# A change to a kernel

A Trainium2 kernel in raw Bass. Each change is traced through the code before it is run; then its result is given, and at the end why.

## The inputs

The reference program's inputs, by name, type and shape:

~~~text
x: float32 [16, 256, 512]
ctx_2048: float32 [16, 256, 512]
L0_attn_qkv_w: float32 [3072, 512]
L0_attn_qkv_b: float32 [3072]
L0_attn_out_w: float32 [512, 2048]
L0_attn_out_b: float32 [512]
L0_attn_sinks: float32 [32]
L0_xattn_ssm_kernel: float32 [32, 512]
L0_xattn_D: float32 [32]
L0_ffn_factors: float32 [8, 512, 512]
L0_ffn_bias: float32 [512]
~~~

## The kernel

This version passes the check below. Parts that the changes do not touch are left out, as marked.

~~~python
import math
from collections import namedtuple
from contextlib import ExitStack
import numpy as np
import concourse.bass as bass
from concourse import mybir
F32 = mybir.dt.float32
I32 = mybir.dt.int32
F32R = mybir.dt.float32r
ALU = mybir.AluOpType
ACT = mybir.ActivationFunctionType
AX = mybir.AxisListType
P = 128
B, T, D = 16, 256, 512
NT = T // P
KD = D // P
HD = 64
NKV, QM = 8, 4
NH = NKV * QM
GS = NKV // 2
NU = QM + 2
NO = GS * QM // 2
SM_SCALE = 1.0 / math.sqrt(HD)
MASKED = 1.0e30
EPS = 1e-5
SK = P + T
CH, CD = 32, 8
RANK = 8
NPAIR = CD * (CD + 1) // 2
BG = 8
ALONE = 6
NBG = B // BG
NY = BG * NPAIR
PADW = P + D
TW = CH * PADW // P
Programs = namedtuple("Programs", "sync tensor scalar gpsimd vector")
def rope_tables():
    theta, scaling, alpha, beta, icl = 150000.0, 32.0, 1.0, 32.0, 256
    half = HD // 2
    freq = theta ** (np.arange(0, HD, 2, dtype=np.float32) / HD)
    conc = 0.1 * math.log(scaling) + 1.0
    low = half * math.log(icl / (beta * 2 * math.pi)) / math.log(theta)
    high = half * math.log(icl / (alpha * 2 * math.pi)) / math.log(theta)
    ramp = np.clip((np.arange(half, dtype=np.float32) - low) / (high - low), 0.0, 1.0)
    mask = 1.0 - ramp
    inv = 1.0 / (scaling * freq) * (1.0 - mask) + 1.0 / freq * mask
# ... lines 47 to 49 left out
    cos, sin = np.tile(cos.T, (GS, 1)), np.tile(sin.T, (GS, 1))
    key = np.stack([cos, -sin, sin], axis=1)
    return np.ascontiguousarray(np.stack([-SM_SCALE * key, key]).astype(np.float32))
def score_masks():
    q, k = np.arange(P)[:, None], np.arange(P)[None, :]
    later = np.where(k > q, MASKED, 0.0)
    return np.concatenate([later, np.zeros((P, P)), q > k, q <= k], axis=1).astype(np.float32)
def wait_apart(eng, passed, *waits):
    for s, v in waits:
        if not isinstance(v, int) or v > 0:
            eng.wait_ge(s, v)
    eng.sem_inc(passed, 1)
class Space:
    def __init__(self, nc, ctx):
        self.nc = nc
        self.big = 0
        self.moving = self.big + B * KD * T
        self.outer = self.moving + 8 * KD * T
        self.tables = self.outer + 3 * NO * D
        self.fsum = self.tables + 6 * T + 2 * GS * HD
        self.probs = self.fsum + KD * D
        self.pairs = self.probs + 8 * T
        words = self.pairs + 4 * NY
        ctx.enter_context(nc.sbuf_tensor("arena", [P, words], F32))
        self.base = nc.sbuf_base - 4 * words
        self.id_sb = ctx.enter_context(nc.sbuf_tensor("id_sb", [P, P], F32))
        self.queries = self.at("queries", self.big, B, KD, T)
        self.factors = self.at("factors", self.fsum, KD, D)
        self.banks = ctx.enter_context(nc.psum_tensor("banks", [P, 2 * KD, 512], F32))
    def at(self, name, first, *dims, dt=F32):
        return self.nc.alloc_sbuf_tensor_at(name, [P, *dims], dt, offset=self.base + 4 * first)
def attention_part(nc, ctx, space, conv, mix, x, wqkv, bqk, bv, wout, bout, sinks, rope, masks, ident, factors, ssm_pad,
                   dcoef, x1_dram, q2_dram, pad_dram, x1_stored, x1t_stored, qk_done, v_done, m_ready, sin_ready, v_ready,
                   qr_ready, masked, pt_masked, ot_lo, out_done, x1_ready, x1t_evac, f_in, tap_out, one_added):
    part_dram = nc.dram_tensor("x_part_rows", [B, T, D], F32).ap()
    xt_dram = nc.dram_tensor("xt_split", [B, 2, P, KD * T], F32).ap()
    def sb(name, shape, dt=F32):
        return ctx.enter_context(nc.sbuf_tensor(name, shape, dt))
    def sem(name):
        return ctx.enter_context(nc.semaphore(name))
    wh = space.at("wh", space.big, NU, KD, T, dt=F32R)
    wl = space.at("wl", space.big + NU * KD * T, NU, KD, T, dt=F32R)
    wol = space.at("wol", space.big + 2 * NU * KD * T, NO, D, dt=F32R)
    woh = space.at("woh", space.outer, NO, D, dt=F32R)
    oTh = space.at("oTh", space.outer + NO * D, 2, NO, T, dt=F32R)
    oTl = space.at("oTl", space.outer + 2 * NO * D, 2, NO, T, dt=F32R)
    xTh = space.at("xTh", space.moving, 2, KD, T, dt=F32R)
    xTl = space.at("xTl", space.moving + 2 * KD * T, 2, KD, T, dt=F32R)
    m1 = space.at("m1", space.moving + 4 * KD * T, 2, 2, T)
    m2 = space.at("m2", space.moving + 5 * KD * T, 2, 2, T)
# ... lines 100 to 105 left out
    bo_sb = sb("bo_sb", [P, D])
    sink_sb = sb("sink_sb", [P, NH])
    mask_sb = sb("mask_sb", [P, 4 * P])
    x_in = sb("x_in", [P, NT, D])
    xn = sb("xn", [P, NT, D])
    stats = sb("stats", [P, NT, 6])
    mv = sb("mv", [P, NT, 2])
    veps = sb("veps", [P, NT])
    rstd = sb("rstd", [P, NT])
    mhalf = sb("mhalf", [P, NT])
    vv = sb("vv", [P, 2, NT, GS * HD])
    pr = space.at("pr", space.probs, 4, 2, T)
    mx = sb("mx", [P, 4, 2 * NT])
    sk = sb("sk", [P, 4, 2 * NT])
    es = sb("es", [P, 4, 2 * NT])
    ac = sb("ac", [P, 4, 2 * NT])
    den = sb("den", [P, 4, 2 * NT])
    rden = sb("rden", [P, 4, 2 * NT])
    pT = sb("pT", [P, 2, 2, SK])
    xb = sb("xb", [P, NT, D])
    x1 = sb("x1", [P, NT, D])
    x1n = xn
    x1T = x_in[:].rearrange("p t d -> p (t d)").rearrange("p (c n) -> p c n", c=KD)
    st2 = sb("st2", [P, NT, 6])
    mv2 = sb("mv2", [P, NT, 2])
    ve2 = sb("ve2", [P, NT])
    rs2 = sb("rs2", [P, NT])
    taps = sb("taps", [P, TW])
    tap_h = sb("tap_h", [P, TW], F32R)
    tap_l = sb("tap_l", [P, TW], F32R)
    through = sb("through", [P, 1])
    sP = space.banks[:, 0:GS]
    wP, pP, vP, oP = [space.banks[:, GS + i] for i in range(4)]
    def flat(a):
        return a.rearrange("p a n -> p (a n)")
    first_raw = [flat(x1[:]), flat(xb[:]), pr[:, 0:2].rearrange("p s a n -> p (s a n)"),
                 pr[:, 2:4].rearrange("p s a n -> p (s a n)")]
# ... lines 143 to 186 left out
    NCONST = 4
    NM, HM = 2 * B // 2, B // 2
    NS = NU + NO // 2
    def wait(eng, s, value):
        if isinstance(value, int) and value <= 0:
            return
        eng.wait_ge(s, value)
    class Body:
        def __init__(self, m, sweep, number=None):
            self.m, self.sweep, self.number = m, sweep, number
            self.first = number == 0
            self.drain = number == NM
            self.joint = number == HM
        def here(self, p, lag):
            n = p - lag
            return not (self.first and n < 0) and not (self.drain and n >= 0)
        def window(self, p):
            return 2 * self.m + p // 4
    def bodies(body):
        for m in range(NM + 1):
            body(Body(m, 0 if m < HM else 1, m))
    def fresh(y, p):
        return y.sweep == 0 and not (y.number == HM - 1 and p >= 4)
    def x_after(y, p):
        return y.sweep == 0 and y.number != HM - 1
    def x_next(y, p, j):
        return p % 4 in (1, 2) and j == 0 and fresh(y, p)
    def late(y, lag, p):
        if y.number is None:
            return y.sweep == 1
        return 2 * y.number + p // 4 - lag >= B
    X1_AT = {2: 0, 4: 1}
    X1_LAST = {2: 0, 3: 1}
    def x1_here(y, p, j):
        tiles = X1_LAST if y.drain and p >= 4 else X1_AT
        return tiles.get(2 * (p % 4) + j) if late(y, 3, p) else None
    UNIT_AT = {0: 0, 1: 1, 3: 2, 5: 3, 6: 4, 7: 5}
    V_UNIT = 4
    def unit_of(p, j):
        return UNIT_AT.get(2 * (p % 4) + j)
    def unit_bank(y, p, n):
        return oP if y.first and p < 4 and n not in (0, V_UNIT) else wP
    def rope_index(n):
        return n if n < V_UNIT else n - 1
    RESIDUAL_AT = {3: 0, 7: 1}
    PARTS_AT = {1: [1], 2: [2, 3], 3: [4], 4: [5, 6], 5: [7], 7: [0]}
    def residual_tile(y, p, j):
        return None if y.first else RESIDUAL_AT.get(2 * (p % 4) + j)
    def parts_of(y, p, j):
        sl = 2 * (p % 4) + j
        if y.first and p < 7 or y.drain and p == 7 and j == 1:
            return []
        return PARTS_AT.get(sl, [])
# ... lines 240 to 252 left out
    def split_last(y, p, j):
        k = 2 * p + j - 1
        if y.first or y.number == 1 and k < 0:
            return []
        if k < 0:
            return split_now(Body(y.m - 1, 0, y.number - 1), 7, 1)
        return split_now(y, k // 2, k % 2)
    def placed(n, w, wo):
        if n < NU:
            return w[:, n].rearrange("p c n -> p (c n)")
        k = 2 * (n - NU)
        return wo[:, k:k + 2].rearrange("p c n -> p (c n)")
    def raw_of(i):
        if i < NS:
            b = i if i < 4 else i % 2
            return first_raw[b], raw_in[b], 16 * ((i + 2) // 2 - 1 if i >= 4 else 1)
        i -= NS
        return second_raw[i % 2], raw2_in[i % 2], 16 * (i // 2 + 1)
    def rows(a, b):
        return a[b].rearrange("(t p) d -> p t d", p=P)
    def sync(sp):
        def load_raw(i):
            gs, n = divmod(i, NS)
            dst, landed, _ = raw_of(i)
            if n < NU:
                sp.dma_start(dst.rearrange("p (c n) -> p c n", c=KD), wqkv[gs, n]).then_inc(landed, 16)
            else:
                sp.dma_start(dst.rearrange("p (c n) -> p c n", c=2), wout[gs, n - NU]).then_inc(landed, 16)
# ... lines 281 to 299 left out
        def x_save(v, s):
            sp.wait_ge(xt_lo, 2 * v + 2)
            for part, t in enumerate((xTh, xTl)):
                sp.dma_start(xt_dram[v, part], t[:, s].rearrange("p c q -> p (c q)").bitcast(F32)).then_inc(xt_saved[s], 16)
        def x_reload(y, v, s):
            wait(sp, qk_done, (QM + 1) * (v - 1))
            wait(sp, v_done, v - 1)
            sp.wait_ge(xt_saved[s], 32 * HM)
            for part, t in enumerate((xTh, xTl)):
                sp.dma_start(t[:, s].rearrange("p c q -> p (c q)").bitcast(F32), xt_dram[v - B, part]).then_inc(xt_loaded[s], 16)
        def x_load(v):
            sp.wait_ge(xn_ready, 2 * v)
            sp.dma_start(x_in[:], rows(x, v)).then_inc(x_landed, 16)
# ... lines 313 to 374 left out
        sp.dma_start(q2_dram[B - 1], x1T).then_inc(x1t_stored, 16)
    def tensor(pe):
        pe.wait_ge(id_in, 16)
        def x_transposes(v, t, bank=wP):
            pe.wait_ge(xn_ready, 2 * v + t + 1)
            if v == 1:
                pe.wait_ge(m_ready, 1)
            elif v > 1:
                pe.wait_ge(m_ready, (QM + 1) * (v - 1) + 2 + t)
            if v > 0:
                wait(pe, xt_lo, 2 * v + t)
            for c in range(KD):
                last = pe.transpose(bank[:, c * P:(c + 1) * P], xn[:, t, c * P:(c + 1) * P], id_sb[:])
            last.then_inc(xt_done, 1)
        def x1_transposes(r, t, roped, bank=wP):
            n = 2 * (r - B) + t
            pe.wait_ge(x1n_ready, n + 1)
            if roped is not None:
                pe.wait_ge(m_ready, roped)
                wait(pe, x1t_evac, n)
            for c in range(KD):
                last = pe.transpose(bank[:, c * P:(c + 1) * P], x1n[:, t, c * P:(c + 1) * P], id_sb[:])
            last.then_inc(x1t_done, 1)
# ... lines 398 to 457 left out
        def p_transposes(y, p, j):
            h = 16 * y.m + 2 * (p - 3) + j
            pe.wait_ge(pn_ready, h + 1)
            wait(pe, pt_masked, h)
            for a in range(2):
                for t in range(NT):
                    last = pe.transpose(pP[:, (2 * a + t) * P:(2 * a + t + 1) * P],
                                        pr[:, (2 * p + 2 + j) % 4, a, t * P:(t + 1) * P], id_sb[:])
            last.then_inc(pt_done, 1)
        def pv(y, u, j):
            h = 16 * y.m + 2 * u + j
            s = j % 2
            pe.wait_ge(pt_masked, h + 1)
            pe.wait_ge(v_ready, y.window(u) + 1)
            wait(pe, ot_lo, h)
            for k in range(NT):
                for a in range(2):
                    g = 2 * j + a
                    last = pe.matmul(vP[a * HD:(a + 1) * HD, k * P:T], vv[:, (u // 4) % 2, k, g * HD:(g + 1) * HD],
                                     pT[:, s, a, 2 * k * P:2 * P + k * P], start=(k == 0), stop=(k == 1))
            last.then_inc(pv_done, 1)
# ... lines 479 to 531 left out
    def scalar(act):
        def split_high(i, n):
            src, landed, count = raw_of(i)
            act.wait_ge(landed, count)
            if i >= NS and n < NU:
                if n == V_UNIT:
                    act.wait_ge(v_done, B)
                else:
                    act.wait_ge(qk_done, (QM + 1) * (B - 1) + rope_index(n) + 1)
            elif i >= NS:
                act.wait_ge(out_done, 8 * (B - 1) + 4 + n - NU + 1)
            act.copy(placed(n, wh, woh), src).then_inc(hi_done, 1)
        def x_high(v, s, t, saves, bank=wP):
            act.wait_ge(xt_done, 2 * v + t + 1)
            wait(act, qk_done, (QM + 1) * (v - 1))
            wait(act, v_done, v - 1)
            wait(act, xt_saved[s], 32 * saves)
            act.copy(xTh[:, s, :, t * P:(t + 1) * P], bank[:].rearrange("p (c n) -> p c n", c=KD)).then_inc(xt_hi, 1)
        def bent(y, p, i, bank):
            v = y.window(p)
            s = (p // 4 + i) % 2
            act.wait_ge(qk_done, (QM + 1) * v + i + 1)
            wait(act, qr_ready, (QM + 1) * v + i - 1)
            for half in range(2):
                last = act.activation(m2[:, s, 1 - half], bank[:, half * T:(half + 1) * T], ACT.Identity,
                                      bias=bqk_sb[:, y.sweep, i, half:half + 1])
            last.then_inc(bent_ready, 1)
# ... lines 559 to 571 left out
        def p_evac(y, p, j):
            h = 16 * y.m + 2 * (p - 3) + j
            act.wait_ge(pt_done, h + 1)
            wait(act, pv_done, h - 1)
            act.copy(pT[:, j, :, 0:P], pP[:].rearrange("p (a k) -> p a k", a=2)[:, :, 0:P]).then_inc(pt_evac, 1)
        def o_high(y, u, j):
            h = 16 * y.m + 2 * u + j
            c = 2 * (u % 4) + j
            act.wait_ge(pv_done, h + 1)
            wait(act, out_done, 8 * (y.window(u) - 2) + 4 + c // 2 + 1)
            act.copy(oTh[:, (u // 4) % 2, c], vP[:, 0:T]).then_inc(ot_hi, 1)
        def x1_evac(r, t, bank=wP):
            n = 2 * (r - B) + t
            act.wait_ge(x1t_done, n + 1)
            wait(act, x1t_stored, 16 * (r - B))
            act.copy(x1T[:, :, t * P:(t + 1) * P], bank[:].rearrange("p (c n) -> p c n", c=KD)).then_inc(x1t_evac, 1)
        act.dma_start(id_sb[:], ident).then_inc(id_in, 16)
        split_high(0, 0)
# ... lines 590 to 593 left out
        def body(y):
            for p in range(8):
# ... lines 596 to 616 left out
                if y.number == 1 and p == 0:
                    act.wait_ge(tap_added, 1)
                    act.copy(tap_h[:], taps[:]).then_inc(tap_hi, 1)
                if y.drain and p in (4, 6):
                    conv.first_queries(act, p // 2 - 2)
# ... lines 622 to 626 left out
    def gpsimd(pool):
        pool.memset(mhalf[:], -0.5).then_inc(mhalf_set, 1)
        pool.wait_ge(mhalf_set, 1)
        def power(src, dst, ready, done, n):
            pool.wait_ge(ready, n)
            pool.tensor_tensor(dst[:], src[:], mhalf[:], ALU.pow).then_inc(done, 1)
        def rotate(y, p, i):
# ... lines 634 to 637 left out
            if y.first and p == 0 and i == 0:
                pool.wait_ge(rope_in, 48)
            pool.tensor_tensor(m2[:, s], m2[:, s], rope_sb[:, 1 if i == 0 else 0, 1:3], ALU.mult).then_inc(sin_ready, 1)
            pool.wait_ge(sin_ready, (QM + 1) * v + i + 1)
            pool.wait_ge(m_ready, (QM + 1) * v + i + 1)
# ... lines 643 to 649 left out
        def sinks_shifted(y, p, j):
            h = 16 * y.m + 2 * (p - 2) + j
            s = (2 * p + j) % 4
            sweep = 0 if y.joint and p < 2 else y.sweep
            head = NH // 2 * sweep + GS * ((p - 2) % 4) + 2 * j
            pool.wait_ge(masked, h + 1)
            pool.tensor_tensor(sk[:, s, :].rearrange("p (a t) -> p a t", a=2), mx[:, s, :].rearrange("p (a t) -> p a t", a=2),
                               sink_sb[:, head:head + 2].unsqueeze(2).broadcast_to([P, 2, NT]), ALU.add).then_inc(sk_ready, 1)
        power(veps, rstd, ve_ready, rstd_ready, 1)
        def split_low(i, n):
            src, _, _ = raw_of(i)
            pool.wait_ge(lo_done, i)
            pool.wait_ge(hi_done, i + 1)
            pool.tensor_tensor(placed(n, wl, wol), src, placed(n, wh, woh).bitcast(F32), ALU.subtract).then_inc(lo_done, 1)
# ... lines 664 to 703 left out
    def vector(dve):
        def layernorm_stats(src, st, t, chain):
            dve.bn_stats(st[:, t, :], src[:, t, :]).then_inc(chain, 1)
        def layernorm_spread(st, mvv, ve, chain, n, ready):
            wait_apart(dve, passed, (chain, 3 * n + 2))
            for t in range(NT):
                last = dve.bn_aggr(mvv[:, t, :], st[:, t, :])
            last.then_inc(chain, 1)
            dve.wait_ge(chain, 3 * n + 3)
            dve.tensor_scalar(ve[:], mvv[:, :, 1], EPS, None, ALU.add).then_inc(ready, 1)
        def layernorm_end(dst, src, mvv, rs, done, t):
            dve.tensor_scalar(dst[:, t, :], src[:, t, :], mvv[:, t, 0:1], rs[:, t:t + 1],
                              ALU.subtract, ALU.mult).then_inc(done, 1)
        def ln1_stats(v, t):
            if t == 0:
                dve.wait_ge(x_landed, 16 * v + 16)
            layernorm_stats(x_in, stats, t, ln_chain)
            if t == NT - 1:
                layernorm_spread(stats, mv, veps, ln_chain, v, ve_ready)
        def ln1_end(v, t):
            dve.wait_ge(rstd_ready, v + 1)
            wait(dve, xt_done, 2 * v - 1 + t)
            layernorm_end(xn, x_in, mv, rstd, xn_ready, t)
        def x_low(v, s, t, bank=wP):
            dve.wait_ge(xt_hi, 2 * v + t + 1)
            dve.tensor_tensor(xTl[:, s, :, t * P:(t + 1) * P], bank[:].rearrange("p (c n) -> p c n", c=KD),
                              xTh[:, s, :, t * P:(t + 1) * P].bitcast(F32), ALU.subtract).then_inc(xt_lo, 1)
        def split_low(i, n):
            src, _, _ = raw_of(i)
            dve.wait_ge(hi_done, i + 1)
            dve.tensor_tensor(placed(n, wl, wol), src, placed(n, wh, woh).bitcast(F32), ALU.subtract).then_inc(lo_done, 1)
        def turned(y, p, i, bank):
            v = y.window(p)
            s = (p // 4 + i) % 2
            tab = rope_sb[:, 1 if i == 0 else 0]
            bias = bqk_sb[:, y.sweep, i]
            wait_apart(dve, passed, (bent_ready, (QM + 1) * v + i + 1), (qr_ready, (QM + 1) * v + i - 1))
            for half in range(2):
                last = dve.scalar_tensor_tensor(m1[:, s, half], bank[:, half * T:(half + 1) * T], bias[:, half:half + 1],
                                                tab[:, 0], ALU.add, ALU.mult)
            last.then_inc(m_ready, 1)
        def v_evac(y, p):
            v = y.window(p)
            dve.wait_ge(v_done, v + 1)
            wait(dve, pv_done, 8 * (v - 1))
            dve.tensor_tensor(vv[:, p // 4], wP[:].rearrange("p (t n) -> p t n", t=NT),
                              bv_sb[:, y.sweep].unsqueeze(1).broadcast_to([P, NT, GS * HD]), ALU.add).then_inc(v_ready, 1)
        def mask_min(y, p, j):
            h = 16 * y.m + 2 * (p - 2) + j
# ... lines 753 to 765 left out
        def divide(y, u, j):
            h = 16 * y.m + 2 * u + j
            s = (2 * u + j) % 4
            dve.wait_ge(es_ready, h + 1)
            dve.tensor_tensor(den[:, s], ac[:, s], es[:, s], ALU.add).then_inc(den_ready, 1)
            dve.wait_ge(den_ready, h + 1)
            dve.reciprocal(rden[:, s], den[:, s]).then_inc(rden_ready, 1)
            dve.wait_ge(rden_ready, h + 1)
            quarters = pr[:, s].rearrange("p a (t k) -> p (a t) k", t=NT)
            dve.tensor_tensor(quarters, quarters, rden[:, s].unsqueeze(2).broadcast_to([P, 2 * NT, P]), ALU.mult).then_inc(pn_ready, 1)
        def mask_transposed(y, p, j):
            h = 16 * y.m + 2 * (p - 3) + j
            dve.wait_ge(pt_evac, h + 1)
            wait(dve, pv_done, h - 1)
            src = pP[:].rearrange("p (a k) -> p a k", a=2)[:, :, P:2 * P]
            dve.tensor_tensor(pT[:, j, :, P:SK].rearrange("p a (u q) -> p a u q", u=2),
                              src.unsqueeze(2).broadcast_to([P, 2, 2, P]),
                              mask_sb[:, 2 * P:4 * P].rearrange("p (u q) -> p u q", u=2).unsqueeze(1).broadcast_to([P, 2, 2, P]),
                              ALU.mult).then_inc(pt_masked, 1)
        def o_low(y, u, j):
            h = 16 * y.m + 2 * u + j
            c = 2 * (u % 4) + j
            dve.wait_ge(ot_hi, h + 1)
            dve.tensor_tensor(oTl[:, (u // 4) % 2, c], vP[:, 0:T], oTh[:, (u // 4) % 2, c].bitcast(F32),
                              ALU.subtract).then_inc(ot_lo, 1)
        def residual(y, p, t):
            r = y.window(p) - 2
            old = late(y, 2, p)
            if old:
                dve.wait_ge(xb_landed, 16 * r + 16)
            else:
                dve.wait_ge(xb_ready, r + 1)
            dve.wait_ge(out_done, 8 * r + 4 * t + 4)
            wait(dve, x1_stored, 16 * r)
            dve.tensor_tensor(x1[:, t, :], oP[:], xb[:, t, :], ALU.add).then_inc(x1_ready, 1)
        def ln2_stats(r, t):
            dve.wait_ge(x1_ready, 2 * r + t + 1)
            layernorm_stats(x1, st2, t, ln2_chain)
            if t == NT - 1:
                layernorm_spread(st2, mv2, ve2, ln2_chain, r - B, ve2_ready)
        def ln2_end(r, t):
            dve.wait_ge(rs2_ready, r - B + 1)
            wait(dve, x1t_done, 2 * (r - B) - 1 + t)
            layernorm_end(x1n, x1, mv2, rs2, x1n_ready, t)
# ... lines 810 to 819 left out
        def body(y):
            for p in range(8):
                for j in range(2):
# ... lines 823 to 837 left out
                    if n is not None and not y.drain:
                        if y.first and n == V_UNIT and p < 4:
                            dve.wait_ge(c_in, 16 * NCONST)
                        if n == V_UNIT:
# ... lines 842 to 844 left out
                    if x_next(y, p, j):
                        x_low(y.window(p) + 1, (p // 4 + 1) % 2, p % 4 - 1)
                    if y.here(p, 2) and not early:
                        mask_min(y, p, j)
                    u, jj = (p - 4, 1) if j == 0 else (p - 3, 0)
# ... lines 850 to 852 left out
                    if sl in (4, 6) and x_after(y, p):
                        ln1_stats(y.window(p) + 2, (sl - 4) // 2)
                    if y.first and p == 0:
                        for t in range(NT):
                            if j == 0:
                                ln1_stats(1, t)
                            else:
                                ln1_end(1, t)
                    elif sl in (0, 1) and fresh(y, p):
                        ln1_end(y.window(p) + 1, sl)
                    if sl == 4 and late(y, 2, p):
# ... lines 864 to 866 left out
                    if sl in (1, 2) and late(y, 3, p):
                        ln2_end(y.window(p) - 3, sl - 1)
                    if y.first:
                        for i, n in split_now(y, p, j):
                            if n < NU:
                                split_low(i, n)
                if y.drain and p >= 4:
                    mix.factors_low(dve, p - 4)
        bodies(body)
        ln2_stats(2 * B - 1, 1)
        for t in range(NT):
            ln2_end(2 * B - 1, t)
    return Programs(sync, tensor, scalar, gpsimd, vector)
def conv_part(nc, ctx, space, ctx_in, pad_dram, q2_dram, x1t_stored, qk_done, v_done, m_ready, sin_ready, v_ready, qr_ready,
              masked, pt_masked, ot_lo, out_done, x1_ready, x1t_evac, tap_out, one_added, res_ready, res_placed):
    def sem(name):
        return ctx.enter_context(nc.semaphore(name))
    kk = space.at("kk", space.tables, 2, KD, 12, BG)
    tap = space.at("tap", space.tables + 2 * KD * 12 * BG, 2, D)
    kv = space.at("kv", space.moving, 2, KD, NY)
    qs = space.at("qs", space.moving + 2304, 2, KD, 12, BG)
    res = space.at("res", space.moving + 3072, 2, KD, CD * BG)
    terms = space.at("terms", space.moving + 5632, 2, KD, 5 * 8 * BG)
    tap_hi = space.at("conv_tap_hi", space.probs, 2, D, dt=F32R)
    tap_lo = space.at("conv_tap_lo", space.probs + 2 * D, 2, D, dt=F32R)
    kv_hi = space.at("kv_hi", space.pairs, 2, NY, dt=F32R)
    kv_lo = space.at("kv_lo", space.pairs + 2 * NY, 2, NY, dt=F32R)
    big = space.queries
    y = space.banks[:].rearrange("p (s c) n -> p s c n", s=2)
    conv_passed = sem("conv_passed")
    q_landed = [sem(f"q_landed{g}") for g in range(NBG)]
    kk_landed = [sem(f"kk_landed{i}") for i in range(2)]
    tap_landed = [sem(f"tap_landed{i}") for i in range(2)]
    kv_ready = sem("kv_ready")
    kv_hi_ready = sem("kv_hi_ready")
    kv_lo_ready = sem("kv_lo_ready")
    qs_ready = sem("qs_ready")
    conv_done = sem("conv_done")
    terms_ready = sem("terms_ready")
    three_added = sem("three_added")
    two_added = sem("two_added")
    NCU = NBG * CH
    NQK, NV = 2 * B * (QM + 1), 2 * B
    order = [(0, h) for h in range(ALONE)] + [(bg, h) for h in range(ALONE, CH) for bg in range(NBG)] + \
            [(1, h) for h in range(ALONE)]
    group = [g for g in range(ALONE)] + [ALONE + i // NBG for i in range(NBG * (CH - ALONE))] + \
            [CH + g for g in range(ALONE)]
    opening = [group.index(g) for g in range(CH + ALONE)]
    finished = [max(u for u in range(NCU) if order[u][0] == bg) + 1 for bg in range(NBG)]
    def where(u):
        return order[u][0], order[u][1], u % 2
    def split(u):
        return ALONE <= u < NCU - ALONE
    def taps_landed(u):
        g = group[u]
        return 16 * sum(3 if split(opening[k]) else 1 for k in range(g % 2, g + 1, 2))
    def diagonals(i, h, columns):
        return bass.AP(tensor=pad_dram.tensor, offset=(i * CH + h) * PADW, ap=[[1, P], [1, columns]])
    def wait(eng, s, value):
        if value > 0:
            eng.wait_ge(s, value)
    def projected(eng):
        eng.wait_ge(qk_done, NQK)
        eng.wait_ge(v_done, NV)
    def load_contexts(sp, u):
        bg, h, s = where(u)
        wait(sp, kv_ready, u - 1)
        sp.dma_start(kk[:, s], ctx_in[bg, h]).then_inc(kk_landed[s], 16)
    def load_taps(sp, u):
        h, g = order[u][1], group[u]
        if u != opening[g]:
            return
        if g > 1:
            sp.wait_ge(conv_done, opening[g - 1])
        whole = D - P if split(u) else D
        sp.dma_start(tap[:, g % 2, 0:whole], diagonals(0, h, whole)).then_inc(tap_landed[g % 2], 16)
        if split(u):
            for i, part in ((1, tap_hi), (2, tap_lo)):
                sp.dma_start(part[:, g % 2].bitcast(F32), diagonals(i, h, D)).then_inc(tap_landed[g % 2], 16)
    def load(sp, u):
        load_contexts(sp, u)
        load_taps(sp, u)
    def load_queries(sp, b):
        sp.wait_ge(x1t_stored, 16 * (b + 1))
        sp.dma_start(big[:, b], q2_dram[b]).then_inc(q_landed[b // BG], 16)
    def first_loads(sp):
        sp.wait_ge(tap_out, 48)
        sp.wait_ge(m_ready, NQK)
        sp.wait_ge(sin_ready, NQK)
        sp.wait_ge(v_ready, NV)
        load(sp, 0)
        load(sp, 1)
        projected(sp)
        for b in range(BG + BG // 2):
            load_queries(sp, b)
    def more_loads(sp):
        load(sp, 2)
        load_contexts(sp, 3)
    def sync(sp):
        load_taps(sp, 3)
        for u in range(4, NCU):
            load(sp, u)
            if u == 4:
                sp.wait_ge(out_done, 8 * NV)
            for b in {4: (12, 13), 5: (14,), 6: (15,)}.get(u, ()):
                load_queries(sp, b)
    def pairs(pool, u):
        s = u % 2
        pool.wait_ge(kk_landed[s], 16 * (u // 2 + 1))
        wait(pool, conv_done, u - 1)
        n = 8 * BG
        k0 = kk[:, s, :, 0:8, :].rearrange("p c i b -> p c (i b)")
        row = k0.ap[1][0]
        shifted = bass.AP(tensor=k0.tensor, offset=k0.offset, ap=[list(k0.ap[0]), [row, KD], [BG, 4], [1, n]])
        pool.tensor_tensor(kv[:, s, :, 0:4 * n].rearrange("p c (d n) -> p c d n", d=4),
                           k0.unsqueeze(2).broadcast_to([P, KD, 4, n]), shifted, ALU.mult)
        pool.tensor_tensor(kv[:, s, :, 4 * n:NY],
                           kk[:, s, :, 0:4, :].rearrange("p c i b -> p c (i b)"),
                           kk[:, s, :, 4:8, :].rearrange("p c i b -> p c (i b)"), ALU.mult).then_inc(kv_ready, 1)
    def first_pairs(pool, u):
        if u == 0:
            projected(pool)
        pairs(pool, u)
    def pairs_high(act, u):
        act.wait_ge(kv_ready, u + 1)
        act.copy(kv_hi[:, u % 2], kv[:, u % 2, 0, :]).then_inc(kv_hi_ready, 1)
    def pairs_low(pool, u):
        pool.wait_ge(kv_hi_ready, u - ALONE + 1)
        pool.tensor_tensor(kv_lo[:, u % 2], kv[:, u % 2, 0, :], kv_hi[:, u % 2].bitcast(F32),
                           ALU.subtract).then_inc(kv_lo_ready, 1)
    def last_sum(pool, u):
        n, s = CD * BG, u % 2
        pool.wait_ge(one_added, u + 1)
        wait(pool, res_placed, u - 1)
        pool.tensor_tensor(res[:, s], terms[:, s, :, n:2 * n], terms[:, s, :, 2 * n:3 * n], ALU.add).then_inc(res_ready, 1)
    def gpsimd(pool):
        for u in range(NCU):
            if u + 2 < NCU:
                pairs(pool, u + 2)
            if u > 0:
                last_sum(pool, u - 1)
            if split(u + 2):
                pairs_low(pool, u + 2)
    def last_result(pool):
        last_sum(pool, NCU - 1)
    def fetch(act, u):
        bg, h, s = where(u)
        wait_apart(act, conv_passed, (q_landed[bg], 16 * BG), (terms_ready, u - 1))
        mine = big[:, bg * BG:(bg + 1) * BG, :, :]
        act.copy(qs[:, s, :, 0:8, :], mine[:, :, :, h * CD:h * CD + 8].rearrange("p b c i -> p c i b"))
        act.copy(qs[:, s, :, 8:12, :], mine[:, :, :, h * CD:h * CD + 4].rearrange("p b c i -> p c i b")).then_inc(qs_ready, 1)
    def place(act, u):
        bg, h, s = where(u)
        wait_apart(act, conv_passed, (q_landed[bg], 16 * BG), (res_ready, u + 1))
        act.copy(big[:, bg * BG:(bg + 1) * BG, :, h * CD:h * CD + CD].rearrange("p b c i -> p c i b"),
                 res[:, s].rearrange("p c (i b) -> p c i b", i=CD)).then_inc(res_placed, 1)
    def first_queries(act, u):
        if u == 0:
            projected(act)
        fetch(act, u)
    def scalar(act):
        for u in range(NCU):
            if 1 <= u < NCU - 1:
                fetch(act, u + 1)
            if split(u + 2):
                pairs_high(act, u + 2)
            if u > 0:
                place(act, u - 1)
    def last_place(act):
        place(act, NCU - 1)
    def products(pe, u):
        s = u % 2
        k = group[u] % 2
        pe.wait_ge(tap_landed[k], taps_landed(u))
        pe.wait_ge(kv_ready, u + 1)
        if split(u):
            pe.wait_ge(kv_lo_ready, u - ALONE + 1)
        wait(pe, one_added, u - 1)
        for c in range(KD):
            if u == 1 and c == KD - 1:
                pe.wait_ge(x1_ready, 2 * NV)
            if u == 2 and c == 2:
                pe.wait_ge(x1t_evac, 2 * B)
            for d in range(c + 1):
                block = slice(d * P, (d + 1) * P)
                if c == d and split(u):
                    for n, (a, b) in enumerate([(tap_hi, kv_hi), (tap_hi, kv_lo), (tap_lo, kv_hi)]):
                        last = pe.matmul(y[:, s, c, 0:NY], a[:, k, block], b[:, s], start=(d == 0 and n == 0), stop=(n == 2))
                else:
                    last = pe.matmul(y[:, s, c, 0:NY], tap[:, k, block], kv[:, s, c - d, :],
                                     start=(d == 0), stop=(d == c))
        last.then_inc(conv_done, 1)
    def first_products(pe):
        pe.wait_ge(masked, 8 * NV)
        products(pe, 0)
    def second_products(pe):
        pe.wait_ge(x1t_evac, 2 * B - 2)
        pe.wait_ge(pt_masked, 8 * NV)
        pe.wait_ge(ot_lo, 8 * NV)
        products(pe, 1)
    def tensor(pe):
        for u in range(2, NCU):
            products(pe, u)
    def unit_terms(dve, u):
        n, s = CD * BG, u % 2
        if u == 0:
            dve.wait_ge(qr_ready, NQK)
        dve.wait_ge(qs_ready, u + 1)
        wait(dve, res_ready, u - 1)
        dve.wait_ge(conv_done, u + 1)
        yy = y[:, s, :, 0:NY]
        q0 = qs[:, s, :, 0:8, :].rearrange("p c i b -> p c (i b)")
        tt = terms[:, s]
        rows = list(tt.ap[0])
        row = [5 * n, KD]
        def at(first, *dims):
            return bass.AP(tensor=tt.tensor, offset=tt.offset + first, ap=[rows, row, *dims])
        dve.tensor_tensor(at(0, [n + BG, 4], [1, n]), yy[:, :, 0:4 * n].rearrange("p c (d n) -> p c d n", d=4),
                          q0.unsqueeze(2).broadcast_to([P, KD, 4, n]), ALU.mult)
        dve.tensor_tensor(at(4 * n + 4 * BG, [1, 4 * BG]), yy[:, :, 4 * n:NY], q0[:, :, 0:4 * BG], ALU.mult)
        dve.tensor_tensor(at(n, [n + BG, 4], [1, BG]), yy[:, :, 4 * n:NY].rearrange("p c (a b) -> p c a b", a=4),
                          qs[:, s, :, 4:8, :], ALU.mult)
        qd = qs[:, s, :, 1:2, :]
        shifted = bass.AP(tensor=qd.tensor, offset=qd.offset, ap=[list(qd.ap[0]), [12 * BG, KD], [BG, 3], [1, n]])
        dve.tensor_tensor(y[:, s, :, NY:NY + 3 * n].rearrange("p c (d n) -> p c d n", d=3),
                          yy[:, :, n:4 * n].rearrange("p c (d n) -> p c d n", d=3),
                          shifted, ALU.mult).then_inc(terms_ready, 1)
    def unit_sums(dve, u):
        n, s = CD * BG, u % 2
        tt = terms[:, s]
        dve.wait_ge(terms_ready, u + 1)
        dve.tensor_tensor(y[:, s, :, 0:3 * n], tt[:, :, 0:3 * n], y[:, s, :, NY:NY + 3 * n],
                          ALU.add).then_inc(three_added, 1)
        dve.wait_ge(three_added, u + 1)
        dve.tensor_tensor(tt[:, :, 0:2 * n], tt[:, :, 3 * n:5 * n], y[:, s, :, 0:2 * n],
                          ALU.add).then_inc(two_added, 1)
        dve.wait_ge(two_added, u + 1)
        dve.tensor_tensor(tt[:, :, 2 * n:3 * n], tt[:, :, 0:n], y[:, s, :, 2 * n:3 * n],
                          ALU.add).then_inc(one_added, 1)
    def first_sums(dve):
        unit_terms(dve, 0)
        unit_sums(dve, 0)
    def vector(dve):
        for u in range(1, NCU - 1):
            unit_terms(dve, u)
            unit_sums(dve, u)
        unit_terms(dve, NCU - 1)
    def last_sums(dve):
        unit_sums(dve, NCU - 1)
# ... lines 1116 to 1119 left out
def mix_part(nc, ctx, space, conv, x1_dram, bias, out, x1_stored, out_done, qk_done, qr_ready, f_in, one_added, res_placed):
    NV = B * NT
    def sb(name, shape):
        return ctx.enter_context(nc.sbuf_tensor(name, shape, F32))
    def sem(name):
        return ctx.enter_context(nc.semaphore(name))
# ... lines 1126 to 1165 left out
    def wait(eng, s, value):
        if value > 0:
            eng.wait_ge(s, value)
    def has(v, lag):
        return 0 <= v - lag < NV
    def factors_high(act):
        act.wait_ge(f_in, 16 * RANK)
        act.wait_ge(qk_done, 2 * B * (QM + 1))
        act.wait_ge(qr_ready, 2 * B * (QM + 1))
        for c in range(KD):
            act.copy(fh[:, c], fsum[:, c]).then_inc(f_hi, 1)
    def factors_low(dve, c):
        dve.wait_ge(f_hi, c + 1)
        dve.tensor_tensor(fl[:, c], fsum[:, c], fh[:, c].bitcast(F32), ALU.subtract).then_inc(f_lo, 1)
    def sync(sp):
        sp.wait_ge(x1_stored, 16 * 2 * B)
        sp.wait_ge(out_done, 8 * 2 * B)
        for b in range(B):
            wait(sp, x2_ready, 2 * b - 2)
            sp.dma_start(xr[:, b % 2], x1_dram[b].rearrange("(t p) d -> p t d", p=P)).then_inc(xr_landed[b % 2], 16)
            if b == 0:
                sp.dma_start(bias3[:], bias.partition_broadcast(P)).then_inc(bias_in, 16)
    def scalar(act):
        def evac(v, t):
            act.wait_ge(n_done, v + 1)
            wait(act, f_done, v - 1)
            act.copy(nTh[:, t], nP[t].rearrange("p (c n) -> p c n", c=KD)).then_inc(n_hi, 1)
        def normalise(v, t):
            act.wait_ge(shift3_ready, v + 1)
            wait(act, n_done, v - 1)
            act.activation(xn3[:, t], x2[:, t], ACT.Identity, bias=shift3[:, t:t + 1],
                           scale=rs3[:, t:t + 1]).then_inc(xn3_ready, 1)
        def store(v, t):
            act.wait_ge(fin_ready, v + 1)
            act.dma_start(rows[v], fin[:, t]).then_inc(stored[t], 16)
# ... lines 1201 to 1213 left out
    def gpsimd(pool):
        pool.memset(mhalf3[:], -0.5).then_inc(half_set, 1)
        pool.wait_ge(half_set, 1)
        pool.wait_ge(bias_in, 16)
        for v in range(NV):
            t = v % 2
            pool.wait_ge(ve3_ready, v + 1)
            pool.tensor_tensor(rs3[:, t:t + 1], ve3[:, t:t + 1], mhalf3[:, t:t + 1], ALU.pow).then_inc(rs3_ready, 1)
            pool.wait_ge(rs3_ready, v + 1)
            pool.tensor_tensor(shift3[:, t:t + 1], nmean3[:, t:t + 1], rs3[:, t:t + 1], ALU.mult).then_inc(shift3_ready, 1)
            wait(pool, fin_ready, v - 3)
            pool.tensor_tensor(x2b[:, v % 4], x2[:, t], bias3[:], ALU.add).then_inc(x2b_ready, 1)
            if v == 1:
                conv.last_result(pool)
    def tensor(pe):
        for v in range(NV + 3):
            t, b = v % 2, v // 2
            if has(v, 0):
                if v < 2:
                    pe.wait_ge(one_added, NBG * CH - 1)
                pe.wait_ge(res_placed, conv.finished[b // BG])
                wait(pe, x2_ready, v - 1)
                for c in range(KD):
# ... lines 1237 to 1254 left out
    def vector(dve):
        def front(v):
# ... lines 1257 to 1267 left out
            dve.tensor_scalar(nmean3[:, t:t + 1], mv3[:, t, 0:1], -1.0, None, ALU.mult)
            dve.tensor_scalar(ve3[:, t:t + 1], mv3[:, t, 1:2], EPS, None, ALU.add).then_inc(ve3_ready, 1)
        def low(v):
            t = v % 2
            dve.wait_ge(n_hi, v + 1)
            dve.tensor_tensor(nTl[:, t], nP[t].rearrange("p (c n) -> p c n", c=KD),
                              nTh[:, t].bitcast(F32), ALU.subtract).then_inc(n_lo, 1)
        for v in range(NV + 4):
# ... lines 1276 to 1281 left out
            if has(v, 4):
# ... lines 1283 to 1285 left out
                dve.scalar_tensor_tensor(fin[:, t], fP[t], 1.0 / math.sqrt(RANK), x2b[:, v % 4],
                                         ALU.mult, ALU.add).then_inc(fin_ready, 1)
            if has(v, 2) and v > 2:
                low(v - 2)
    Mix = namedtuple("Mix", "factors_high factors_low sync tensor scalar gpsimd vector")
    return Mix(factors_high, factors_low, sync, tensor, scalar, gpsimd, vector)
def decoder_layer(nc, x, ctxt, wqkv, bqk, bv, wout, bout, sinks, ssm_pad, dcoef, factors, bias, rope, masks, ident, out):
    x1_dram = nc.dram_tensor("x1_rows", [B, T, D], F32).ap()
    q2_dram = nc.dram_tensor("q2_cols", [B, P, KD, T], F32).ap()
    pad_dram = nc.dram_tensor("padded_taps", [3, P, TW], F32).ap()
    with ExitStack() as ctx:
        def sem(name):
            return ctx.enter_context(nc.semaphore(name))
        space = Space(nc, ctx)
        x1_stored = sem("x1_stored")
        x1t_stored = sem("x1t_stored")
        qk_done = sem("qk_done")
        v_done = sem("v_done")
        m_ready = sem("m_ready")
        sin_ready = sem("sin_ready")
        v_ready = sem("v_ready")
        qr_ready = sem("qr_ready")
        masked = sem("masked")
        pt_masked = sem("pt_masked")
        ot_lo = sem("ot_lo")
        out_done = sem("out_done")
        x1_ready = sem("x1_ready")
        x1t_evac = sem("x1t_evac")
        f_in = sem("f_in")
        tap_out = sem("tap_out")
        one_added = sem("one_added")
        res_ready = sem("res_ready")
        res_placed = sem("res_placed")
        conv = conv_part(nc, ctx, space, ctxt, pad_dram, q2_dram, x1t_stored, qk_done, v_done, m_ready, sin_ready, v_ready,
                         qr_ready, masked, pt_masked, ot_lo, out_done, x1_ready, x1t_evac, tap_out, one_added, res_ready, res_placed)
        mix = mix_part(nc, ctx, space, conv, x1_dram, bias, out, x1_stored, out_done, qk_done, qr_ready, f_in, one_added, res_placed)
        attention = attention_part(nc, ctx, space, conv, mix, x, wqkv, bqk, bv, wout, bout, sinks, rope, masks, ident, factors,
                                   ssm_pad, dcoef, x1_dram, q2_dram, pad_dram, x1_stored, x1t_stored, qk_done, v_done, m_ready,
                                   sin_ready, v_ready, qr_ready, masked, pt_masked, ot_lo, out_done, x1_ready, x1t_evac, f_in,
                                   tap_out, one_added)
        block = ctx.enter_context(nc.Block())
        @block.sync
        def _(sp):
            attention.sync(sp)
            conv.sync(sp)
            mix.sync(sp)
        @block.tensor
        def _(pe):
            attention.tensor(pe)
            conv.tensor(pe)
            mix.tensor(pe)
        @block.scalar
        def _(act):
            attention.scalar(act)
            conv.scalar(act)
            mix.scalar(act)
        @block.gpsimd
        def _(pool):
            attention.gpsimd(pool)
            conv.gpsimd(pool)
            mix.gpsimd(pool)
        @block.vector
        def _(dve):
            attention.vector(dve)
            conv.vector(dve)
            mix.vector(dve)
# ... lines 1352 to 1355 left out
    def turned(v):
        return v.reshape((2, GS, -1, 2, HD // 2) + v.shape[1:]).swapaxes(1, 2).swapaxes(2, 3)
    def halves(q, k):
        return np.concatenate([turned(k), turned(q)], axis=1)
# ... lines 1360 to 1385 left out
def kernel(**inputs):
    import concourse.bacc as bacc
    from concourse.bass_utils import run_bass_kernel_spmd
    nc = bacc.Bacc("TRN2", target_bir_lowering=False, num_devices=1)
    arrays = layout(inputs)
    args = {name: nc.dram_tensor(f"in_{name}", a.shape, mybir.dt.from_np(a.dtype), kind="ExternalInput").ap()
            for name, a in arrays.items()}
    out = nc.dram_tensor("out_rows", [B, T, D], F32, kind="ExternalOutput").ap()
    decoder_layer(nc, out=out, **args)
    r = run_bass_kernel_spmd(nc, [{f"in_{name}": a for name, a in arrays.items()}], core_ids=[0])
    return r.results[0]["out_rows"]
~~~

## The check

Each version is built for the chip and then run in the instruction-level simulator with its race detector on. The run must end, and the outputs must be finite and agree with the reference within bounds. A version can fail by a data race, a semaphore race, a deadlock, NaN or inf, wrong values, a read of memory that it has not written, or a refusal by the build. The simulator fills memory that was never written with NaN and refuses most reads of bytes that still belong to an earlier tile. The race detector takes semaphore waits and drains, with what follows from them, as order. Queue order serves between TensorE's matmuls and transposes, except in the row-tile case below; on another engine it does not order a compute instruction's write after an earlier compute instruction's read, whatever the distance. It also counts as data races, when nothing orders them, two engines on one PSUM bank and 32-partition quadrant, reads included; two matmuls from different row tiles of one tiling mode into one bank and quadrant; and two Pool instructions in which different Q7 cores both read or both write the same 16 partitions, the cores being counted from each operand's start partition. A wait on an engine's compute instruction covers its earlier compute instructions. Most reads of SBUF or PSUM bytes last written under another tensor's name are refused, padding included.

## Change 1, to the kernel above

~~~diff
--- before.py
+++ after.py
@@ -69,7 +69,7 @@
         self.fsum = self.tables + 6 * T + 2 * GS * HD
         self.probs = self.fsum + KD * D
         self.pairs = self.probs + 8 * T
-        words = self.pairs + 4 * NY
+        words = self.pairs + 8 * NY
         ctx.enter_context(nc.sbuf_tensor("arena", [P, words], F32))
         self.base = nc.sbuf_base - 4 * words
         self.id_sb = ctx.enter_context(nc.sbuf_tensor("id_sb", [P, P], F32))
@@ -889,8 +889,8 @@
     terms = space.at("terms", space.moving + 5632, 2, KD, 5 * 8 * BG)
     tap_hi = space.at("conv_tap_hi", space.probs, 2, D, dt=F32R)
     tap_lo = space.at("conv_tap_lo", space.probs + 2 * D, 2, D, dt=F32R)
-    kv_hi = space.at("kv_hi", space.pairs, 2, NY, dt=F32R)
-    kv_lo = space.at("kv_lo", space.pairs + 2 * NY, 2, NY, dt=F32R)
+    kv_hi = space.at("kv_hi", space.pairs, 2, 2, NY, dt=F32R)
+    kv_lo = space.at("kv_lo", space.pairs + 4 * NY, 2, 2, NY, dt=F32R)
     big = space.queries
     y = space.banks[:].rearrange("p (s c) n -> p s c n", s=2)
     conv_passed = sem("conv_passed")
@@ -898,6 +898,8 @@
     kk_landed = [sem(f"kk_landed{i}") for i in range(2)]
     tap_landed = [sem(f"tap_landed{i}") for i in range(2)]
     kv_ready = sem("kv_ready")
+    kv_first_ready = sem("kv_first_ready")
+    kv_equal_ready = sem("kv_equal_ready")
     kv_hi_ready = sem("kv_hi_ready")
     kv_lo_ready = sem("kv_lo_ready")
     qs_ready = sem("qs_ready")
@@ -938,7 +940,7 @@
             return
         if g > 1:
             sp.wait_ge(conv_done, opening[g - 1])
-        whole = D - P if split(u) else D
+        whole = D - 2 * P if split(u) else D
         sp.dma_start(tap[:, g % 2, 0:whole], diagonals(0, h, whole)).then_inc(tap_landed[g % 2], 16)
         if split(u):
             for i, part in ((1, tap_hi), (2, tap_lo)):
@@ -970,29 +972,63 @@
                 sp.wait_ge(out_done, 8 * NV)
             for b in {4: (12, 13), 5: (14,), 6: (15,)}.get(u, ()):
                 load_queries(sp, b)
+    def contexts(u):
+        k0 = kk[:, u % 2, :, 0:8, :].rearrange("p c i b -> p c (i b)")
+        row = k0.ap[1][0]
+        def later(first, apart, count, half):
+            c = 2 * half if half is not None else 0
+            n = KD if half is None else 2
+            return bass.AP(tensor=k0.tensor, offset=k0.offset + c * row + first * BG,
+                           ap=[list(k0.ap[0]), [row, n], [BG, count], [1, 8 * BG]])
+        return k0, later
     def pairs(pool, u):
         s = u % 2
         pool.wait_ge(kk_landed[s], 16 * (u // 2 + 1))
         wait(pool, conv_done, u - 1)
         n = 8 * BG
-        k0 = kk[:, s, :, 0:8, :].rearrange("p c i b -> p c (i b)")
-        row = k0.ap[1][0]
-        shifted = bass.AP(tensor=k0.tensor, offset=k0.offset, ap=[list(k0.ap[0]), [row, KD], [BG, 4], [1, n]])
+        k0, later = contexts(u)
         pool.tensor_tensor(kv[:, s, :, 0:4 * n].rearrange("p c (d n) -> p c d n", d=4),
-                           k0.unsqueeze(2).broadcast_to([P, KD, 4, n]), shifted, ALU.mult)
+                           k0.unsqueeze(2).broadcast_to([P, KD, 4, n]), later(0, 1, 4, None), ALU.mult)
         pool.tensor_tensor(kv[:, s, :, 4 * n:NY],
                            kk[:, s, :, 0:4, :].rearrange("p c i b -> p c (i b)"),
                            kk[:, s, :, 4:8, :].rearrange("p c i b -> p c (i b)"), ALU.mult).then_inc(kv_ready, 1)
+    def unequal_pairs(pool, u, half):
+        s, c = u % 2, slice(2 * half, 2 * half + 2)
+        pool.wait_ge(kk_landed[s], 16 * (u // 2 + 1))
+        if half or not split(u - 2):
+            pool.wait_ge(conv_done, u - 1)
+        n = 8 * BG
+        k0, later = contexts(u)
+        pool.tensor_tensor(kv[:, s, c, n:4 * n].rearrange("p c (d n) -> p c d n", d=3),
+                           k0[:, c].unsqueeze(2).broadcast_to([P, 2, 3, n]), later(1, 1, 3, half), ALU.mult)
+        pool.tensor_tensor(kv[:, s, c, 4 * n:NY],
+                           kk[:, s, c, 0:4, :].rearrange("p c i b -> p c (i b)"),
+                           kk[:, s, c, 4:8, :].rearrange("p c i b -> p c (i b)"),
+                           ALU.mult).then_inc(kv_ready if half else kv_first_ready, 1)
+    def equal_pairs(act, u, half):
+        s, c = u % 2, slice(2 * half, 2 * half + 2)
+        if not half:
+            act.wait_ge(kk_landed[s], 16 * (u // 2 + 1))
+        if not half and split(u - 2):
+            act.wait_ge(kv_lo_ready, u - 2 - ALONE + 1)
+        else:
+            act.wait_ge(conv_done, u - 1)
+        last = act.activation(kv[:, s, c, 0:8 * BG], kk[:, s, c, 0:8, :].rearrange("p c i b -> p c (i b)"), ACT.Square)
+        if half:
+            last.then_inc(kv_equal_ready, 1)
     def first_pairs(pool, u):
         if u == 0:
             projected(pool)
         pairs(pool, u)
     def pairs_high(act, u):
-        act.wait_ge(kv_ready, u + 1)
-        act.copy(kv_hi[:, u % 2], kv[:, u % 2, 0, :]).then_inc(kv_hi_ready, 1)
+        equal_pairs(act, u, 0)
+        act.wait_ge(kv_first_ready, u - ALONE + 1)
+        wait(act, conv_done, u - 1)
+        act.copy(kv_hi[:, u % 2], kv[:, u % 2, 0:2, :]).then_inc(kv_hi_ready, 1)
+        equal_pairs(act, u, 1)
     def pairs_low(pool, u):
         pool.wait_ge(kv_hi_ready, u - ALONE + 1)
-        pool.tensor_tensor(kv_lo[:, u % 2], kv[:, u % 2, 0, :], kv_hi[:, u % 2].bitcast(F32),
+        pool.tensor_tensor(kv_lo[:, u % 2], kv[:, u % 2, 0:2, :], kv_hi[:, u % 2].bitcast(F32),
                            ALU.subtract).then_inc(kv_lo_ready, 1)
     def last_sum(pool, u):
         n, s = CD * BG, u % 2
@@ -1001,7 +1037,10 @@
         pool.tensor_tensor(res[:, s], terms[:, s, :, n:2 * n], terms[:, s, :, 2 * n:3 * n], ALU.add).then_inc(res_ready, 1)
     def gpsimd(pool):
         for u in range(NCU):
-            if u + 2 < NCU:
+            if split(u + 2):
+                unequal_pairs(pool, u + 2, 0)
+                unequal_pairs(pool, u + 2, 1)
+            elif u + 2 < NCU:
                 pairs(pool, u + 2)
             if u > 0:
                 last_sum(pool, u - 1)
@@ -1041,6 +1080,7 @@
         pe.wait_ge(kv_ready, u + 1)
         if split(u):
             pe.wait_ge(kv_lo_ready, u - ALONE + 1)
+            pe.wait_ge(kv_equal_ready, u - ALONE + 1)
         wait(pe, one_added, u - 1)
         for c in range(KD):
             if u == 1 and c == KD - 1:
@@ -1049,9 +1089,10 @@
                 pe.wait_ge(x1t_evac, 2 * B)
             for d in range(c + 1):
                 block = slice(d * P, (d + 1) * P)
-                if c == d and split(u):
+                if c - d < 2 and split(u):
                     for n, (a, b) in enumerate([(tap_hi, kv_hi), (tap_hi, kv_lo), (tap_lo, kv_hi)]):
-                        last = pe.matmul(y[:, s, c, 0:NY], a[:, k, block], b[:, s], start=(d == 0 and n == 0), stop=(n == 2))
+                        last = pe.matmul(y[:, s, c, 0:NY], a[:, k, block], b[:, s, c - d], start=(d == 0 and n == 0),
+                                         stop=(d == c and n == 2))
                 else:
                     last = pe.matmul(y[:, s, c, 0:NY], tap[:, k, block], kv[:, s, c - d, :],
                                      start=(d == 0), stop=(d == c))
~~~

### Trace

1. The hunks, in order.
- `Space`: `words` grows by 4*NY = 1152 words, 4608 bytes per partition.
- `kv_hi`, `kv_lo`: reshaped to [2, 2, NY], with `kv_lo` at `pairs + 4*NY`.
- Two new semaphores: `kv_first_ready`, `kv_equal_ready`.
- `load_taps`: plain `tap` shrinks to D - 2P columns for split units.
- `pairs`: refactored through `contexts`/`later`.
- New `unequal_pairs` on Pool and `equal_pairs` on ScalarE. Both read `kk` and write `kv`.
- `pairs_high`: now computes squares, copies two chunks, then computes more squares. `pairs_low` covers two chunks.
- `gpsimd`: split units take two `unequal_pairs` calls.
- `products`: one more wait, and three-term matmuls for `c - d < 2`.

2. Constants: NBG = 2, NCU = 64, NY = 288, n = 64. `split(u)` holds for u = 6..57.
The `kv_hi` area is 2*2*288 = 1152 words, equal to 4*NY, and `kv_lo` has the same size. Together they fill 8*NY, which matches `words`. The total of all tensors cannot be formed from the printed lines, and the growth is small.

3. Do the narrower taps still cover what is read? For a split unit the plain branch needs c - d >= 2, which gives (2,0), (3,0) and (3,1). The columns end at 256, and D - 2P = 256.
`tap_hi` and `tap_lo` hold all D columns. The count of three DMAs per split group in `taps_landed` still stands.

4. Accumulation flags. For c = 2 the order is d = 0 plain with `start=True`, then d = 1 and d = 2 with three matmuls each and no start. `stop` falls only at d == c and n == 2.
For c = 0 and c = 1, start is at d = 0, n = 0. Each group has its own bank `y[:, s, c]`. The fp32r pieces have 288 columns, inside one bank.

5. Is the refactored `pairs` unchanged? `later(0, 1, 4, None)` has offset 0, [row, 4], [BG, 4], [1, 64], which is the old pattern. `later(1, 1, 3, half)` starts at 2*half rows plus 8, for shifts 1..3.
The Square fills shift 0, columns 0:64. Columns 64:256 and 256:288 come from Pool, so all 288 are written. Every operand is in SBUF and legal for its engine.

6. Semaphore counts. `kv_ready` still rises once per unit. `kv_first_ready`, `kv_equal_ready`, `kv_hi_ready` and `kv_lo_ready` rise once per split unit, so unit 6 waits for 1 and unit 57 for 52. Each has a single incrementing engine.

7. Can it hang? At loop u = 4 ScalarE issues `fetch(5)`, then the squares of unit 6, which wait for `conv_done >= 5`. `products(4)` needs `kv_ready >= 5` and `one_added >= 3`. Those rest on earlier fetches and sums.
For unit 8, ScalarE waits for `kv_lo_ready >= 1`, set by Pool's `pairs_low(6)` at the end of its loop 4. That needs ScalarE's copy of unit 6, issued earlier. No cycle appears here.

8. Who reads `kk`, and who may overwrite it? The loader is
`wait(sp, kv_ready, u - 1)` then `sp.dma_start(kk[:, s], ctx_in[bg, h])`.
For unit 8 it waits for `kv_ready >= 7`, whose seventh increment is Pool's `unequal_pairs(6, 1)`. Slot 0 is the slot unit 6 uses.
Before the change Pool was the only reader of `kk`. Now ScalarE also reads it: `act.activation(kv[:, s, c, 0:8 * BG], kk[:, s, c, 0:8, :]..., ACT.Square)`.

9. Does anything put unit 6's squares before that DMA? Pool's `unequal_pairs(6, 0)` and `(6, 1)` wait for `kk_landed` and `conv_done >= 5`. Neither waits for ScalarE's squares of unit 6.
Pool's first wait on `kv_hi_ready` for unit 6 is in `pairs_low(6)`, issued after the seventh `kv_ready` increment.
On the sync queue, `load_taps(6)` waits for `conv_done >= opening[5]` = 5. `load_taps(7)` returns early, since `opening[group[7]]` is 6. `products(6)`, which waits for `kv_equal_ready`, gives only conv_done 7.
Therefore the DMA of unit 8 is unordered against both reads of `kk[:, 0]` by ScalarE. The second is the more exposed, because it comes after the `kv_hi` copy, which waits for `kv_first_ready`.

10. A middle trip, unit 30. The load of unit 32 waits for `kv_ready >= 31`. The last tap wait before it is in `load_taps(30)`, for `conv_done >= 28`.
Pool has passed `pairs_low(29)`, hence ScalarE's copy for unit 29, which precedes ScalarE's squares for 30. The same hole is open, and it repeats up to the load of unit 59 over unit 57.

11. WAR on `kv` inside Pool. `unequal_pairs(8, 0)` skips `conv_done` because `split(6)` is true, and writes `kv[:, 0, 0:2, 64:288]`. Pool's earlier reader is `pairs_low(6)`, which reads `kv[:, 0, 0:2, :]`.
Between them Pool waits for `conv_done >= 6`, `one_added >= 5`, `res_placed >= 3`, `kv_hi_ready >= 2` and `kk_landed`. ScalarE's chain to that second copy waits for `conv_done >= 6`, and none of these follows from `kv_lo_ready >= 1`. Under the check, queue order on Pool does not order this write after the read. This is a second unordered pair.

12. The other writers of `kv`. ScalarE's half 0 waits for `kv_lo_ready` when unit u - 2 is split, and its half 1 comes after a `conv_done` wait. TensorE reads only chunks 2 and 3 of `kv` in split units, so skipping `conv_done` for chunks 0 and 1 harms nothing there. The `kv_hi` overwrite waits for `conv_done >= u - 1`. Unit 58's `pairs` waits for conv_done 57, so `products(56)` has ended.

13. The copy into `kv_hi` reads the squares that ScalarE has just written, with no wait naming that write. The printed waits do not cover it. The Trainium skill's VectorE page warns that a same-engine read-after-write can be stale without a semaphore, citing a ScalarE accumulator case. This is a further doubt of the same class.

14. Forecast: the `kk` reload against ScalarE's squares is unordered from unit 8 on, on every schedule. The Pool WAR on `kv` is a second fault and the ScalarE read-after-write a possible third. All are memory races, and no hang or build refusal comes before them. A data race should be reported.

Verdict before the run: it fails with a data race (chance of passing: 4 in 100).

### Result

The version was refused by the build.

~~~text
AssertionError: ran out of SBUF while allocating tensor x1 (dt.float32[128, 2, 512]); need 4096B, have 3392B (base=225952, top=229344)
  line 1435, in kernel: decoder_layer(nc, out=out, **args)
  line 1363, in decoder_layer: attention = attention_part(nc, ctx, space, conv, mix, x, wqkv, bqk, bv, wout, bout, sinks, rope, masks, ident, factors,
  line 126, in attention_part: x1 = sb("x1", [P, NT, D])
  line 87, in sb: return ctx.enter_context(nc.sbuf_tensor(name, shape, dt))
~~~

## Trying a fix

Allocating `x1` needs 4096B; 225952 to 229344 leaves 3392B. `words = self.pairs + 8 * NY` added 1152 words, 4608B; without it 8000B would be free. `x1` onwards, the printed tensors need about 6.1KB, so trimming 704B would not do. `vv` owns 4096B that are dead before unit 6, so it can share the new `kv_lo` area: 1024 words in 1152. Net growth becomes 512B. `conv_done` 5 follows every `pv`, orders ScalarE's `kv_hi` copy and thereby Pool's `kv_lo` write. Steps 8 to 11 and 13 also found real hidden faults. The `kk` reload must wait for both squares, Pool's half 0 for `kv_lo_ready`, and the `kv_hi` copy for its squares, so each half must increment `kv_equal_ready`.

~~~diff
--- before.py
+++ after.py
@@ -114,5 +114,5 @@
     rstd = sb("rstd", [P, NT])
     mhalf = sb("mhalf", [P, NT])
-    vv = sb("vv", [P, 2, NT, GS * HD])
+    vv = space.at("vv", space.pairs + 4 * NY, 2, NT, GS * HD)
     pr = space.at("pr", space.probs, 4, 2, T)
     mx = sb("mx", [P, 4, 2 * NT])
@@ -934,4 +934,6 @@
         bg, h, s = where(u)
         wait(sp, kv_ready, u - 1)
+        if split(u - 2):
+            sp.wait_ge(kv_equal_ready, 2 * (u - 2 - ALONE + 1))
         sp.dma_start(kk[:, s], ctx_in[bg, h]).then_inc(kk_landed[s], 16)
     def load_taps(sp, u):
@@ -998,4 +1000,6 @@
         if half or not split(u - 2):
             pool.wait_ge(conv_done, u - 1)
+        else:
+            pool.wait_ge(kv_lo_ready, u - 2 - ALONE + 1)
         n = 8 * BG
         k0, later = contexts(u)
@@ -1015,6 +1019,5 @@
             act.wait_ge(conv_done, u - 1)
         last = act.activation(kv[:, s, c, 0:8 * BG], kk[:, s, c, 0:8, :].rearrange("p c i b -> p c (i b)"), ACT.Square)
-        if half:
-            last.then_inc(kv_equal_ready, 1)
+        last.then_inc(kv_equal_ready, 1)
     def first_pairs(pool, u):
         if u == 0:
@@ -1023,4 +1026,5 @@
     def pairs_high(act, u):
         equal_pairs(act, u, 0)
+        act.wait_ge(kv_equal_ready, 2 * (u - ALONE) + 1)
         act.wait_ge(kv_first_ready, u - ALONE + 1)
         wait(act, conv_done, u - 1)
@@ -1081,5 +1085,5 @@
         if split(u):
             pe.wait_ge(kv_lo_ready, u - ALONE + 1)
-            pe.wait_ge(kv_equal_ready, u - ALONE + 1)
+            pe.wait_ge(kv_equal_ready, 2 * (u - ALONE + 1))
         wait(pe, one_added, u - 1)
         for c in range(KD):
~~~

After `x1`, about 3.4KB should remain for roughly 2.1KB of printed tensors; left-out allocations are the space risk. `vv` is written before `pv` reads it, and its last reads precede the first `kv_lo` write. The new waits name only earlier work: the load of unit u waits for squares of unit u - 2, which need `conv_done` u - 3, so no cycle appears. `kv_equal_ready` now rises twice per split unit, and all three waits count that. A use of these bytes in left-out lines remains possible. Chance of passing: 80 in 100.

The patched version passed the check.

The run confirms that the space suffices and that the check finds no race; it tested no race hunk alone, and the patched version was not run on a chip. The patch cures the refusal; `vv` gives up its own bytes. Step 11 is not among the "real hidden faults": the order existed, so Pool's `kv_lo_ready` wait is redundant. "each half must increment" is too strong: a second semaphore would serve. The `kk` loads of units 8 to 59 now also wait for squares.

## Why change 1 failed

The rule comes from the message: on-chip tensors must fit together. The arena is allocated first, so any growth of `words` moves each later `sb(...)` tensor up. Before the change the smaller `words` left room for the whole list. A tensor that is dead before the pair copies begin can share their area, provided that waits order its last reads before their first writes.

On a chip. The build refuses this version, so no program exists and nothing reaches a chip.

The trace in hindsight. Step 2 went wrong: "The total of all tensors cannot be formed from the printed lines, and the growth is small." A lower bound was enough. The arena is 45312 words, 181248 bytes. The printed tensors from `id_sb` to `xb` add 27736, and `x1` 4096: 213080. The Trainium skill's SBUF page gives about 208 KiB usable, 212992 bytes. The same printed sum before the change, through `through`, is 210476.

Step 11's Pool race is false. ScalarE's copy for unit 7 waits for `kv_first_ready` at 2, which covers `pairs_low(6)`. Pool waits for that copy through `kv_hi_ready` at 2 in `pairs_low(7)`, before `unequal_pairs(8, 0)`. The same holds for later units.

By the printed lines the `kk` reload race of steps 8 to 10 and the missing order in step 13 are likely real, but no run showed either: the build stopped first, and the patched version already had waits against both. Step 14's claim that no build refusal comes first had no sum behind it.

To carry over. When a change enlarges or adds an SBUF tensor, add up in bytes the printed tensors that hold bytes of their own (here the arena once, not its `space.at` views) as a lower bound against the roughly 208 KiB that the skill gives as usable, even if some allocations cannot be seen. A sum above the limit, of tensors that hold bytes of their own at the same time, shows a refusal; a sum below it does not yet show a fit.
